# A change to a kernel

A Trainium2 kernel in raw Bass. Each change is traced through the code before it is run; then its result is given, and at the end why.

## The inputs

From the reference program:

~~~python
kernel_name = 'mk_sandwich_d2_jaxref_r4_773f9b'
~~~

The reference program's inputs, by name, type and shape:

~~~text
L0_attn_hidden_states: float32 [4, 512, 512]
L0_attn_in_proj_w: float32 [1024, 512]
L0_attn_gate_proj_w: float32 [1024, 512]
L0_attn_out_proj_w: float32 [512, 1024]
L0_attn_conv_weight: float32 [1024, 4]
L0_attn_conv_bias: float32 [1024]
L0_attn_dt_w: float32 [16, 64]
L0_attn_dt_b: float32 [16]
L0_attn_A_log: float32 [16, 64]
L0_attn_B: float32 [16, 64]
L0_attn_C: float32 [16, 64]
L0_attn_D: float32 [16, 64]
L0_ffn_gate_weight: float32 [8, 512]
L0_ffn_gate_up_weights: float32 [8, 704, 512]
L0_ffn_down_weights: float32 [8, 512, 352]
L0_ffn_shared_gate_up: float32 [1408, 512]
L0_ffn_shared_down: float32 [512, 704]
L1_attn_Wq: float32 [512, 2048]
L1_attn_Wk: float32 [512, 2048]
L1_attn_Wv: float32 [512, 2048]
L1_attn_Wa: float32 [512, 16]
L1_attn_ba: float32 [16]
L1_attn_Wb: float32 [512, 16]
L1_attn_bb: float32 [16]
L1_attn_Wg: float32 [512, 2048]
L1_attn_Wo: float32 [2048, 512]
L1_attn_qcw: float32 [2048, 4]
L1_attn_qcb: float32 [2048]
L1_attn_kcw: float32 [2048, 4]
L1_attn_kcb: float32 [2048]
L1_attn_vcw: float32 [2048, 4]
L1_attn_vcb: float32 [2048]
L1_attn_ln_w: float32 [128]
L1_attn_ln_b: float32 [128]
L1_ffn_switch_w: float32 [8, 262144]
L1_ffn_switch_b: float32 [8]
L1_ffn_w1: float32 [8, 32, 32]
L1_ffn_b1: float32 [8, 32]
L1_ffn_w2: float32 [8, 32, 32]
L1_ffn_b2: float32 [8, 32]
L1_ffn_w3: float32 [512, 512]
L1_ffn_b3: float32 [512]
~~~

## The kernel

This version passes the check below. Parts that the changes do not touch are left out, as marked.

~~~python
from contextlib import ExitStack
import concourse.bass as bass
from concourse import mybir
from concourse.alu_op_type import AluOpType as ALU
ACT = mybir.ActivationFunctionType
AX = mybir.AxisListType
F32 = mybir.dt.float32
U32 = mybir.dt.uint32
I32 = mybir.dt.int32
P = 128
DM = 512
KD = DM // P
NB = 4
SEQ = 512
TPB = SEQ // P
NT = NB * TPB
# ... lines 17 to 19 left out
TAPS = 4
# ... lines 21 to 32 left out
NH = 16
DH = 128
HG = 4
# ... lines 36 to 44 left out
KEPT = [NB - 2, NB - 1]
AHEAD = 5
class Program:
# ... lines 48 to 55 left out
    def swdge_sem(self, name):
        return self.lasting.enter_context(self.nc.semaphore(name))
# ... lines 58 to 75 left out
    c["ident"] = pr.sb(stack, "ident", [P, P])
# ... lines 77 to 95 left out
def phase_ssm(pr, con, XT, s_gu0, early):
# ... lines 97 to 99 left out
    T1 = TAPS - 1
    RS = 15
    with ExitStack() as st:
# ... lines 103 to 126 left out
        pj, dtp = early[0:2], early[2:4]
# ... lines 128 to 140 left out
        conv_step = sem("conv_step")
# ... lines 142 to 192 left out
        def _(e):
            e.memset(con["eps"][:, :], EPS).then_inc(made, 1)
            e.memset(con["ones"][:, :], 1.0).then_inc(made, 1)
            e.memset(con["ident"][:, :], 0.0).then_inc(made, 1)
# ... lines 197 to 217 left out
        def _(e):
# ... lines 219 to 229 left out
            def project_in(m):
# ... lines 231 to 233 left out
                elif m >= 2:
                    e.wait_ge(conv_step, (m - 1) * T1)
# ... lines 236 to 239 left out
            def project_gate(m):
# ... lines 241 to 247 left out
                for k in range(KD):
                    mm = e.matmul(gate_bank(m)[:, :], w_gate[:, k, c * P:(c + 1) * P], XT[:, b, k, :],
                                  start=(k == 0), stop=(k == KD - 1))
                mm.then_inc(gt_ready, 1)
            def step_size(m):
# ... lines 253 to 256 left out
                elif m == HT + 3:
                    e.wait_ge(conv_step, m * T1)
                elif m >= 2 * HT + 2:
                    e.wait_ge(pos_done, m - 1)
                elif m >= HT and step_bank(m) is not yo[m % 2]:
                    e.wait_ge(pos_done, m - 3)
                e.matmul(step_bank(m)[:, :], dt_mat[:, c, :], xc[:, c, :], start=True, stop=True).then_inc(dt_ready, 1)
            def out(b, t, lo, hi):
                if lo == 0 and b * TPB + t >= 2:
                    e.wait_ge(y_free, b * TPB + t - 1)
                elif lo == 0 and t == 0:
                    e.wait_ge(gt_free, 2 * HT + 2)
                elif lo == 0:
                    e.wait_ge(conv_step, (2 * HT + 3) * T1)
# ... lines 271 to 278 left out
            for c in range(TPB):
# ... lines 280 to 282 left out
                for k in range(KD):
                    mm = e.transpose(turned0[c % 2][:, k, :], yn[:, c, k * P:(k + 1) * P], con["ident"][:, :])
# ... lines 285 to 332 left out
            def shared_up(b, dst, col, n):
                for k in range(KD):
                    e.matmul(dst[0:n, :], s_gu0[:, k, col:col + n], XT[:, b, k, :], start=(k == 0), stop=(k == KD - 1))
# ... lines 336 to 340 left out
            e.wait_ge(conv_step, NB * CT * T1)
            shared_up(0, pj[0], lo, width)
# ... lines 343 to 352 left out
            shared_up(1, pj[1], lo, width)
# ... lines 354 to 358 left out
        def _(e):
            def turn_tile(i, c):
                e.wait_ge(turn_ready, i * TPB + c + 1)
                e.activation(XT[:, i % NB, :, c * P:(c + 1) * P], turned[:, :, :], ACT.Copy).then_inc(xt_done, 1)
# ... lines 363 to 365 left out
            def first(m):
# ... lines 367 to 370 left out
                e.activation(conv[:, c % 2, :], in_bank(m)[:, :], ACT.Identity, bias=conv_b[:, c:c + 1],
                             scale=conv_w[:, c, TAPS - 1:TAPS]).then_inc(tap_done, 1)
# ... lines 373 to 376 left out
            def silu(m):
                c = m % CT
                e.wait_ge(conv_step, (m + 1) * T1)
# ... lines 380 to 383 left out
            def step_size(m):
# ... lines 385 to 389 left out
                e.activation(s, z, ACT.Abs, bias=dt_b[:, c:c + 1]).then_inc(soft_step, 1)
                e.activation(pos[:, c % 2, :], z, ACT.Relu, bias=dt_b[:, c:c + 1]).then_inc(pos_done, 1)
# ... lines 392 to 394 left out
                e.activation(s, s, ACT.Ln, bias=1.0).then_inc(soft_step, 1)
# ... lines 396 to 401 left out
            def take_y(b, t):
# ... lines 403 to 405 left out
                e.activation(y[:, t, :], yo[t % 2][:, :], ACT.Copy, scale=0.5).then_inc(y_free, 1)
            def root_first(c):
                e.wait_ge(means, c + 1)
                e.activation(ve[:, c:c + 1], mv[:, c, 1:2], ACT.Ln, bias=con["eps"][:, :]).then_inc(ln0_done, 1)
                e.wait_ge(ln0_done, c + 1)
                e.activation(rs[:, c:c + 1], ve[:, c:c + 1], ACT.Exp, scale=-0.5).then_inc(rstd0_done, 1)
            def turn_first(c):
                e.wait_ge(turn_ready, c + 1)
                e.activation(XT[:, 0, :, c * P:(c + 1) * P], turned0[c % 2][:, :, :], ACT.Copy).then_inc(xt_done, 1)
# ... lines 415 to 427 left out
            for h in range(NH2):
                m = HT * h
                e.preload_act_table_set("silu_and_others")
                first(m)
                for i in range(1, HT):
                    first(m + i)
# ... lines 434 to 461 left out
            def root(v, c):
                at = ve if v == 0 else rt
                e.wait_ge(last_mean[v], c + 1)
                e.activation(at[:, c:c + 1], mv[:, c, 1:2], ACT.Ln, bias=con["eps"][:, :]).then_inc(last_ln[v], 1)
# ... lines 466 to 488 left out
        def _(e):
# ... lines 490 to 533 left out
            def taps(m):
                c = m % CT
                e.wait_ge(tap_done, m + 1)
                for s in range(1, TAPS):
                    if s > 1:
                        e.wait_ge(conv_step, m * T1 + s - 1)
                    o = conv[:, c % 2, s:SEQ]
                    e.scalar_tensor_tensor(o, in_bank(m)[:, 0:SEQ - s], conv_w[:, c, TAPS - 1 - s:TAPS - s], o,
                                           ALU.mult, ALU.add).then_inc(conv_step, 1)
# ... lines 543 to 587 left out
            for h in range(NH2):
# ... lines 589 to 594 left out
                elif h < NB - 1:
                    between[1] = lambda: first_norm(h + 1)
                for i in range(HT):
                    taps(m + i)
# ... lines 599 to 701 left out
class KeptShared:
    def __init__(self, XT, s_gu0):
        tiles = XT[:, :, :, :].rearrange("p b k s -> p (b k) s")
        self.w_dn = tiles[:, NB * KD - NSH * len(FT):, :].rearrange("p (i f) d -> p i f d", i=NSH)
        gated = s_gu0[:, :, :].rearrange("p k f -> p (k f)")[:, 0:len(KEPT) * SEQ]
# ... lines 707 to 710 left out
        spare = s_gu0[:, :, :].rearrange("p k f -> p (k f)")[:, len(KEPT) * SEQ:len(KEPT) * SEQ + len(FT) * DM]
# ... lines 712 to 722 left out
def phase_moe_shared(pr, con, XT, w_gu, gu_loaded, rt, s_gu0, rows_in, kept, early):
    nc, io = pr.nc, pr.io
    NF = NSH * len(FT)
    with ExitStack() as st:
# ... lines 727 to 732 left out
        hs = [sb(f"hs{i}", [P, SEQ]) for i in range(2)]
        act = sb("act", [P, NF + NB - 1, SEQ])
        gate_rows = sb("gate_rows", [NE, NB, SEQ])
# ... lines 736 to 831 left out
        def _(e):
            def gate_logits(b):
                e.wait_ge(rows_copied, b + 1)
                for c in range(TPB):
                    mm = e.transpose(logits[:, b * TPB + c, :], gate_rows[:, b, c * P:(c + 1) * P], con["ident"][0:NE, 0:NE])
# ... lines 837 to 840 left out
                for dst, mask in ((earlier, "before"), (in_tile, "ones")):
                    mm = e.matmul(dst, con[mask][:, :], t["key"][:, :, :], start=True, stop=True)
                mm.then_inc(counts_ready, 1)
            def up(s):
# ... lines 845 to 851 left out
                for dst, col, ready in ((g_of(s), lo, g_ready), (u_of(s), FE + lo, u_ready)):
                    n = width + NE if f == GATED and ready is u_ready else width
                    for k in range(KD):
                        mm = e.matmul(dst[0:n, :], s_gu[:, k, col:col + n], XT[:, b, k, :],
# ... lines 856 to 861 left out
            def downs(b):
# ... lines 863 to 884 left out
            downs(0)
            for b in range(1, NB):
                for s in of_batch(b):
                    up(s)
                if b not in KEPT:
                    downs(b)
        @block.scalar
        def _(e):
            def silus(of):
                for s in of:
# ... lines 895 to 900 left out
                    if f == GATED:
                        e.wait_ge(u_ready, s + 1)
                        e.activation(gate_rows[:, s, :], u_of(s)[GW:GW + NE, :], ACT.Copy).then_inc(rows_copied, 1)
            def copies(b):
                for c in range(TPB):
                    e.wait_ge(y_ready, TPB * b + c + TPB + 1)
                    e.wait_ge(y_stored[c % 2], 16 * (TPB // 2 * b + c // 2) + 16)
                    e.activation(y[c % 2][:, :], y_ps[c][:, :], ACT.Copy).then_inc(y_copied, 1)
# ... lines 909 to 1035 left out
def phase_moe_experts(pr, con, w_gu, gu_loaded, rt, rows_in, kept):
    nc, io = pr.nc, pr.io
    NF = len(FT)
    with ExitStack() as st:
# ... lines 1040 to 1048 left out
        g_ps, u_ps = two(ps, "g", [P, SEQ]), two(ps, "u", [P, SEQ])
# ... lines 1050 to 1123 left out
        def _(e):
            def turn_rows(t, par, half):
                e.wait_ge(x_loaded[par], 16 * half + 16)
                for k in range(KD):
                    mm = e.transpose(xt_ps[:, k, :], x[par][:, k * P:(k + 1) * P], con["ident"][:, :])
# ... lines 1129 to 1146 left out
            def tile(t, par, half):
# ... lines 1148 to 1166 left out
                for f, (lo, width) in enumerate(FT):
                    mm = e.transpose(at_ps[0:width, f, :], act[par][:, lo:lo + width], con["ident"][:, :])
# ... lines 1169 to 1174 left out
        def _(e):
            e.preload_act_table_set("silu_and_others")
            def copy_xT(t, par):
                e.wait_ge(xt_ready, t + 3)
                e.activation(xT[par][:, :, :], xt_ps[:, :, :], ACT.Copy).then_inc(xt_done, 1)
            def copy_y(t, par, half):
                e.wait_ge(y_ready, t + 1)
                e.wait_ge(y_stored[par], 16 * half + 16)
                e.activation(y[par][:, :], y_ps[par][:, :], ACT.Copy).then_inc(y_copied, 1)
# ... lines 1184 to 1203 left out
class DeltaInput:
    def __init__(self, pr, stack):
        sb = lambda n, s: pr.sb(stack, "c_" + n, s)
        self.w = {m: sb("w_" + m, [P, KD, HG * DH]) for m in "gkqv"}
        self.conv_t = [sb(f"conv_t{i}", [P, 3, HG, TAPS + 1]) for i in range(2)]
        self.heads = {m: sb(f"{m}T0", [P, HG, SEQ]) for m in "kq"}
        self.heads["v"] = sb("vT", [P, HG, SEQ])
        self.xs0 = sb("xs0", [P, KD, SEQ])
        self.conv = sb("conv", [P, 4, SEQ])
# ... lines 1213 to 1221 left out
def phase_moe_out(pr, con, XT, rt, tab, first, kept):
    nc, io = pr.nc, pr.io
    T1 = TAPS - 1
    UNITS = 3 * HG
    PJ = 3
    with ExitStack() as st:
# ... lines 1228 to 1239 left out
        w_ab, bias = sb("w_ab", [P, KD, 2 * NH]), sb("bias", [P, 2 * NH])
        z, soft = sb("z", [P, NT, 2 * NH]), sb("soft", [P, NT, 2 * NH])
        log_decay, log_beta = sb("log_decay", [P, NG, NB, TPB, HG]), sb("log_beta", [P, NG, NB, TPB, HG])
        from_middle = sb("from_middle", [P, P])
        cum, cum_rows = (yn[:, i, 0:2 * P].rearrange("p (k m) -> p k m", m=P) for i in range(2))
        cum0, row0 = soft[:, TPB, 0:TPB * HG], soft[0:TPB * HG, NT - TPB:, :].rearrange("q j m -> q (j m)")
        turned = [pr.ps(st, f"o_ps_tp{i}", [P, KD, P]) for i in range(2)]
        z_ps = pr.ps(st, "o_ps_z", [P, NT, 2 * NH])
# ... lines 1248 to 1253 stand in the diff
        picked_loaded = [[pr.swdge_sem(f"o_picked_loaded{i}{c}") for c in range(TPB)] for i in range(2)]
        half_sum, y_done = sem("half_sum"), sem("y_done")
        y_stats, y_means, y_ln_done, y_rstd, y_offset = sem("y_stats"), sem("y_means"), sem("y_ln_done"), sem("y_rstd"), sem("y_offset")
        x_stats, x_means, x_ln_done, x_rstd, x_offset = sem("x_stats"), sem("x_means"), sem("x_ln_done"), sem("x_rstd"), sem("x_offset")
        y_normed, x_new, x_normed = sem("y_normed"), sem("x_new"), sem("x_normed")
# ... lines 1259 to 1263 left out
        pj_ready, tap_done, conv_step, silu_done = sem("pj_ready"), sem("tap_done"), sem("conv_step"), sem("silu_done")
        z0_done, soft0_step, logs0_done, gain0_done = sem("z0_done"), sem("soft0_step"), sem("logs0_done"), sem("gain0_done")
        cum0_ready, cum0_copied, row0_ready, row0_copied, row0_stored = (sem(n) for n in ("cum0_ready", "cum0_copied", "row0_ready", "row0_copied", "row0_stored"))
        G0_loaded, G0_masked, G0_biased, not_yet_made = sem("G0_loaded"), sem("G0_masked"), sem("G0_biased"), sem("not_yet_made")
        delta_loaded = sem("delta_loaded")
        down_ready, down_copied = sem("down_ready"), sem("down_copied")
        downs = [(b, c) for b in KEPT for c in range(TPB)]
        kept_sum = {b: tile for b, tile in zip(KEPT, (first.conv, first.xs0))}
        shared_sum = lambda b, c: kept_sum[b][:, c, :] if b in KEPT else shared[b][:, c, :]
        block = st.enter_context(nc.Block())
        dest = lambda u: first.heads["kqv"[u // HG]][:, u % HG, :]
        @block.sync
        def _(e):
# ... lines 1277 to 1282 left out
            e.dma_start(bias[:, :], io["b_ab"].partition_broadcast(P)).then_inc(ab_loaded, 16)
            e.dma_start(first.conv_t[0][:, :, :, :], io["conv_t"][0]).then_inc(taps_loaded, 16)
            e.dma_start(first.w["k"][:, :, :], io["w_k"][0]).then_inc(w_loaded["k"], 16)
            load(1)
            for m in "qv":
                e.dma_start(first.w[m][:, :, :], io["w_" + m][0]).then_inc(w_loaded[m], 16)
            for b in range(NB):
# ... lines 1290 to 1292 left out
                e.dma_start(io["xt_d"][b], XT[:, b, :, :]).then_inc(xt_stored, 16)
# ... lines 1294 to 1296 left out
                if b == 0:
                    e.dma_start(first.conv_t[1][:, :, :, :], io["conv_t"][0]).then_inc(delta_loaded, 16)
                if b == 1:
                    e.wait_ge(down_ready, len(downs))
                    e.dma_start(first.w["g"][:, :, :], io["w_g"][0]).then_inc(delta_loaded, 16)
                if b == 2:
                    e.wait_ge(row0_copied, 1)
                    e.dma_start(io["cum0_d"], row0).then_inc(row0_stored, 16)
# ... lines 1305 to 1311 left out
                    e.dma_start(first.xs0[:, :, :], io["xt_d"][0]).then_inc(delta_loaded, 16)
# ... lines 1313 to 1339 left out
        def _(e):
            def down(i):
                b, c = downs[i]
                if i >= PJ:
                    e.wait_ge(down_copied, i - PJ + 1)
                order = [GATED] + UNGATED
                for f in order:
                    width = FT[f % len(FT)][1]
                    mm = e.matmul(pj[i % PJ][:, :], kept.act(b, f)[0:width, c * P:(c + 1) * P], kept.w_dn[0:width, f // len(FT), f % len(FT), :],
                                  start=(f == order[0]), stop=(f == order[-1]))
                mm.then_inc(down_ready, 1)
            def turn(b):
                for c in range(TPB):
# ... lines 1353 to 1356 left out
                    for k in range(KD):
                        mm = e.transpose(turned[c % 2][:, k, :], xn[:, c, k * P:(k + 1) * P], con["ident"][:, :])
                    mm.then_inc(turn_ready, 1)
            def gate_logits(b):
# ... lines 1361 to 1364 left out
                for c in range(TPB):
                    for k in range(KD):
                        mm = e.matmul(z_ps[:, b * TPB + c, :], XT[:, b, k, c * P:(c + 1) * P], w_ab[:, k, :],
                                      start=(k == 0), stop=(k == KD - 1))
                mm.then_inc(z_ready, 1)
            def unit(u):
                m, h = "kqv"[u // HG], u % HG
                if h == 0:
# ... lines 1373 to 1384 stand in the diff
                e.wait_ge(middle_made, 1)
                e.wait_ge(logs0_done, 2)
                e.matmul(cum_ps[0][:, 0:TPB * HG], from_middle[:, :], log_decay[:, 0, 0, :, :].rearrange("p c h -> p (c h)"),
# ... lines 1388 to 1423 stand in the diff
            mm.then_inc(rows_ready, 1)
        @block.scalar
        def _(e):
            def scale(b, src, dst, mv_ready, mv, ln, rs, nb, ln_done, rstd, offset, normed):
                e.wait_ge(mv_ready, TPB * (b + 1))
                e.activation(ln[:, :], mv[:, :, 1], ACT.Ln, bias=con["eps"][:, :]).then_inc(ln_done, 1)
# ... lines 1430 to 1433 left out
                for c in range(TPB):
                    e.activation(dst[:, c, :], src[:, c, :], ACT.Identity, bias=nb[:, c:c + 1], scale=rs[:, c:c + 1]).then_inc(normed, 1)
# ... lines 1436 to 1443 left out
            def take_turned(b):
                for c in range(TPB):
                    e.wait_ge(turn_ready, b * TPB + c + 1)
                    e.activation(XT[:, b, :, c * P:(c + 1) * P], turned[c % 2][:, :, :], ACT.Copy).then_inc(xt_done, 1)
            def tap(u):
                m, h = u // HG, u % HG
# ... lines 1450 to 1456 stand in the diff
                e.activation(dest(u), dest(u), ACT.Silu).then_inc(silu_done, 1)
            def take_down(i):
                b, c = downs[i]
                e.wait_ge(down_ready, i + 1)
                e.activation(kept_sum[b][:, c, :], pj[i % PJ][:, :], ACT.Copy).then_inc(down_copied, 1)
            def soft_plus(of, done, step):
# ... lines 1463 to 1467 left out
                e.activation(soft[:, of, :], soft[:, of, :], ACT.Ln, bias=1.0).then_inc(step, 1)
# ... lines 1469 to 1474 left out
            take_down(5)
            take_down(6)
            take_turned(0)
            scale_y(1)
            take_down(7)
# ... lines 1480 to 1504 stand in the diff
            e.preload_act_table_set("natural_log_exp_and_others")
            tap(9)
# ... lines 1507 to 1519 stand in the diff
        def _(e):
            def means(b, src, ready, stats, st_, mv_ready, mv):
                for c in range(TPB):
                    ready(c)
                    e.bn_stats(st_[:, c, :], src[:, c, :]).then_inc(stats, 1)
# ... lines 1525 to 1530 left out
            def sums(b):
                i = b % 2
                weight = lambda k, c: rt.weight[:, k, b * TPB + c:b * TPB + c + 1]
                if b in KEPT:
                    e.wait_ge(down_copied, TPB * KEPT.index(b) + TPB)
# ... lines 1536 to 1545 left out
            def residual(b):
                e.wait_ge(x_loaded[b % 2], 16 * (b // 2 + 1))
                for c in range(TPB):
                    e.wait_ge(y_normed, TPB * b + c + 1)
                    e.tensor_tensor(x[b % 2][:, c, :], x[b % 2][:, c, :], yn[:, c, :], ALU.add).then_inc(x_new, 1)
                means(b, x[b % 2], lambda c: e.wait_ge(x_new, TPB * b + c + 1), x_stats, x_st, x_means, x_mv)
            def taps(u):
                m, h = u // HG, u % HG
                e.wait_ge(tap_done, u + 1)
                for s in range(1, TAPS):
# ... lines 1556 to 1562 stand in the diff
            of_group = lambda a, g, of: a[:, :, of + g * HG:of + (g + 1) * HG]
            as_rows = lambda t, g: t[:, g].rearrange("p b c h -> p (b c) h")
            e.tensor_scalar(from_middle[:, :], con["upto"][:, :], con["upto"][:, P // 2 - 1:P // 2], None, ALU.subtract).then_inc(middle_made, 1)
            for b in range(2):
                sums(b)
                y_shift(b)
                residual(b)
                x_shift(b)
            sums(2)
            y_shift(2)
# ... lines 1573 to 1584 stand in the diff
                e.scalar_tensor_tensor(table[:, 0, 0, :, :], z[:, 0:TPB, of_heads], 0.0, soft[:, 0:TPB, of_heads],
# ... lines 1586 to 1599 stand in the diff
            taps(9)
            e.wait_ge(soft_step, 3)
            for i, table in enumerate((log_decay, log_beta)):
                for g in range(NG):
                    e.scalar_tensor_tensor(as_rows(table, g), of_group(z, g, NH * i), 0.0, of_group(soft, g, NH * i),
                                           ALU.min, ALU.subtract).then_inc(logs_done, 1)
            taps(10)
            taps(11)
# ... lines 1608 to 1612 left out
def phase_moe(pr, con, XT, rt, s_gu0, kept, early, banks):
    with ExitStack() as weights:
# ... lines 1615 to 1617 left out
        phase_moe_shared(pr, con, XT, w_gu, gu_loaded, rt, s_gu0, rows_in, kept, early)
        banks.close()
        phase_moe_experts(pr, con, w_gu, gu_loaded, rt, rows_in, kept)
def gate_tables(pr, stack):
# ... lines 1622 to 1625 left out
    tab["xs1"] = pr.sb(stack, "c_xs1", [P, KD, SEQ])
    return tab
def phase_delta(pr, con, XT, tab, given):
    nc, io = pr.nc, pr.io
    HC = HG * DH
    H4 = [P, HG, P]
    NR = NG * NB
    TAP_STEPS = TAPS - 1
    KEY_SCALE = DH ** -0.5
# ... lines 1635 to 1642 left out
    with ExitStack() as st:
# ... lines 1644 to 1646 left out
        w, conv_t = given.w, given.conv_t
        in_XT = [XT[:, b, :, :].rearrange("p c (h m) -> p c h m", h=HG) for b in range(NB)]
        ln_w, ln_b = sb("ln_w", [P, DH]), sb("ln_b", [P, DH])
        xs = [given.xs0, tab["xs1"]]
        heads = [given.heads, {m: sb(f"{m}T1", [P, HG, SEQ]) for m in "kq"}]
        heads[1]["v"] = given.heads["v"]
        gates = [sb(f"gate{i}", [P, TPB, HG, DH]) for i in range(2)]
        conv = given.conv
        gain, before, upto, whole = ([tab[k][:, r // NB, r % NB] for r in range(NR)] for k in ("gain", "decay_before", "decay_upto", "decay_all"))
# ... lines 1656 to 1659 left out
        kd = sb("kd", [P, TPB - 1, HG, DH])
        S = sb("S", [P, HG, DH])
        err = sb("err", [P, HG, DH])
# ... lines 1663 to 1674 left out
        pj = [ps(f"pj{i}", [P, SEQ]) for i in range(2)]
        kk_ps, kq_ps, d_ps, z_ps, r_ps, t_ps = (ps(k, [P, SEQ]) for k in ("kk", "kq", "d", "z", "r", "t"))
        by_head = lambda bank: bank[:, :].rearrange("p (h m) -> p h m", h=HG)
        kk, kq, d4, z4, r4, t4 = (by_head(x) for x in (kk_ps, kq_ps, d_ps, z_ps, r_ps, t_ps))
        gate_bank = lambda xb, i: z_ps if i == 1 else pj[(xb + i) % 2]
# ... lines 1680 to 1687 left out
        bank_of = [[pj[(s + u + (u > HG + 1)) % 2] for u in range(CONVS)] for s in range(2)]
# ... lines 1689 to 1703 left out
        conv_step = sem("conv_step")
# ... lines 1705 to 1731 left out
        ahead_bank = [pj[n % 2] for n in range(AHEAD)]
# ... lines 1733 to 1739 left out
        def _(e):
# ... lines 1741 to 1747 left out
            def load_round(q):
                e.dma_start(xs[q % 2][:, :, :], io["xt_d"][q % NB]).then_inc(xs_loaded[q % 2], 16)
                e.dma_start(conv_t[q % 2][:, :, :, :], io["conv_t"][q // NB]).then_inc(ct_loaded[q % 2], 16)
# ... lines 1751 to 1760 left out
            for r in range(NR):
# ... lines 1762 to 1771 left out
                if r + 2 < NR:
                    e.wait_ge(gp_ready, TPB * r + TPB)
                    e.wait_ge(conv_step, TAP_STEPS * (CONVS * (r + 1) + 2))
# ... lines 1775 to 1809 left out
        def _(e):
            for s, k in ((conv_step, (CONVS + 2) * TAP_STEPS), (silu_done, CONVS + 4), (ot_done, 2), (ot_stored, 16),
# ... lines 1812 to 1869 left out
        def _(e):
            def unit(q, xb, u, halves_=(0, 1), xs_at=None, ks=None):
                for half in halves_:
                    if half == 0:
                        if u == 0:
                            e.wait_ge(xs_loaded[xb], xs_at)
                        if u % HG == 0:
                            e.wait_ge(w_ready["kqv"[u // HG]], q + 1)
                        if u == HG - 1:
                            e.wait_ge(kd_done, (TPB - 1) * q)
                        elif u == HG:
                            e.wait_ge(g_copied, TPB * q)
                        elif u == HG + 1:
                            e.wait_ge(A_done, TPB * q)
                        elif u == HG + 2:
                            e.wait_ge(g_copied, TPB * q - 1)
                        elif u == HG + 3:
                            e.wait_ge(conv_step, TAP_STEPS * (CONVS * q + u))
                        else:
                            e.wait_ge(conv_step, TAP_STEPS * (CONVS * q + u + 1))
                    for k in ks or range(half * KD // 2, (half + 1) * KD // 2):
                        mm = e.matmul(bank_of[xb][u][:, :], w["kqv"[u // HG]][:, k, (u % HG) * DH:(u % HG + 1) * DH], xs[xb][:, k, :],
                                      start=(k == 0), stop=(k == KD - 1))
                mm.then_inc(pj_ready, 1) if k == KD - 1 else None
            def gate_piece(r, xb, i, last):
                if i == 0:
# ... lines 1896 to 1898 left out
                    e.wait_ge(conv_step, TAP_STEPS * (CONVS * (r + 1) + (2 if last else 4)))
                elif i == 1:
# ... lines 1901 to 1904 left out
                else:
                    e.wait_ge(g_copied, TPB * r + i - 1)
                    if i == TPB - 1 and not last:
                        e.wait_ge(conv_step, TAP_STEPS * (CONVS * (r + 1) + 5))
# ... lines 1909 to 1911 left out
            def out_part(n, of):
                for h in of:
                    if h == 0:
                        e.wait_ge(ahead_loaded[n], 16)
                        if n == 0:
                            e.wait_ge(conv_step, TAP_STEPS * (CONVS * (NR - 1) + CONVS + 1))
                        elif n < 3:
# ... lines 1919 to 1927 left out
            def turn_out(q, c):
# ... lines 1929 to 1931 left out
                for h in range(HG):
                    mm = e.transpose(d4[:, h, :], o[:, c, h, :], con["ident"][:, :])
                mm.then_inc(ot_ready, 1)
            def a_round(r, buf, half, last=False):
                qT, kT, vT = (heads[buf][m] for m in "qkv")
                chunk = lambda a, h, c: a[:, h, c * P:(c + 1) * P]
                def next_unit(u, halves_=(0, 1)):
                    if not last:
                        unit(r + 1, 1 - buf, u, halves_, 16 * half + 16)
# ... lines 1941 to 1946 left out
                for c in range(TPB):
# ... lines 1948 to 1950 left out
                    elif after_first(r):
# ... lines 1952 to 1961 left out
                    if c < TPB - 1:
                        if c > 0:
                            e.wait_ge(kd_done, r * (TPB - 1) + c)
                        for h in range(HG):
                            mm = e.transpose(r4[:, h, :], chunk(kT, h, c), con["ident"][:, :])
# ... lines 1967 to 1975 left out
                for c in range(TPB):
# ... lines 1977 to 1979 left out
                    for h in range(HG):
                        mm = e.transpose(t4[:, h, :], chunk(vT, h, c), con["ident"][:, :])
# ... lines 1982 to 1984 left out
                    elif c == 2:
# ... lines 1986 to 1997 left out
                def r_blocks():
# ... lines 1999 to 2003 left out
                    if not last:
                        e.wait_ge(conv_step, TAP_STEPS * (CONVS * (r + 1) + HG + 2))
# ... lines 2006 to 2055 left out
                for c in range(TPB):
# ... lines 2057 to 2081 left out
                    if c == 0 and not last:
                        e.wait_ge(conv_step, TAP_STEPS * (CONVS * (r + 1) + 2 * HG))
# ... lines 2084 to 2108 left out
        def _(e):
# ... lines 2110 to 2112 left out
            def tap(q, buf, u, ct_at):
                m, h = u // HG, u % HG
                if u == 0:
                    e.wait_ge(ct_loaded[buf], ct_at)
                e.wait_ge(pj_ready, CONVS * q + u + 1)
                e.wait_ge(silu_done, CONVS * q + u + 1)
                e.activation(conv[:, u % 4, :], bank_of[buf][u][:, :], ACT.Identity, bias=conv_t[buf][:, m, h, TAPS:TAPS + 1],
                             scale=conv_t[buf][:, m, h, TAPS - 1:TAPS]).then_inc(tap_done, 1)
            def silu(q, buf, u):
                e.wait_ge(conv_step, TAP_STEPS * (CONVS * q + u + 3))
                e.activation(heads[buf]["kqv"[u // HG]][:, u % HG, :], conv[:, u % 4, :], ACT.Silu).then_inc(silu_done, 1)
            def store(n, dst):
                e.wait_ge(ot_ready, n + 1)
                e.wait_ge(ot_stored, 16 * n + 16)
                e.activation(oT[:, :, :], d4, ACT.Copy).then_inc(ot_done, 1)
                e.wait_ge(ot_done, n + 3)
                e.dma_start(dst, oT[:, :, :]).then_inc(ot_stored, 16)
            def norm_root(q):
                step = q * RSTD_STEPS
                e.wait_ge(o_mean, NM * q + NM)
                e.activation(o_ve[:, :], o_mv[:, :, 1], ACT.Ln, bias=con["eps"][:, :]).then_inc(o_rstd, 1)
                e.wait_ge(o_rstd, step + 1)
                e.activation(o_rs[:, :], o_ve[:, :], ACT.Exp, scale=-0.5).then_inc(o_rstd, 1)
            def norm_apply(q, c):
                if c == 0:
                    e.wait_ge(o_rstd, (q + 1) * RSTD_STEPS)
                for h in range(HG):
                    i = c * HG + h
                    e.activation(o[:, c, h, :], o[:, c, h, :], ACT.Identity, bias=o_nb[:, i:i + 1],
                                 scale=o_rs[:, i:i + 1]).then_inc(o_normed, 1)
            def keep(n):
                e.wait_ge(ahead_ready, n + 1)
                e.activation(given.kept_out(n), ahead_bank[n][:, :], ACT.Copy).then_inc(ahead_kept, 1)
            ot_round = io["ot_d"].rearrange("g b c p h m -> (g b) c p h m")
            def a_round(r, buf, half, last=False):
                next_tap = lambda u: None if last else tap(r + 1, 1 - buf, u, 16 * half + 16)
# ... lines 2149 to 2158 left out
                if after_first(r):
                    tap(r, buf, CONVS - 1, None)
                for c in range(TPB):
# ... lines 2162 to 2167 left out
                    for q in range(TPB):
                        on_q = slice(32 * q, 32 * q + 32)
                        e.activation(corners[on_q, c, :, :], negL[on_q, c, :, on_q], ACT.Copy).then_inc(corner_cut, 1)
# ... lines 2171 to 2186 left out
                for c in range(TPB - 1):
# ... lines 2188 to 2190 left out
                    e.activation(negv[:, c], t4, ACT.Copy, scale=-1.0).then_inc(v_done, 1)
# ... lines 2192 to 2195 left out
                e.activation(negv[:, TPB - 1], t4, ACT.Copy, scale=-1.0).then_inc(v_done, 1)
# ... lines 2197 to 2199 left out
                def spread(dst, src, q, done):
                    on_q = slice(32 * q, 32 * q + 32)
                    e.activation(dst[on_q, :, :, on_q].rearrange("p c h m -> p (c h) m"),
                                 src[on_q].rearrange("p c h m -> p (c h) m"), ACT.Copy).then_inc(done, 1)
# ... lines 2204 to 2209 left out
                for b, (up, down) in enumerate(zip(even_of, odd_of)):
                    e.wait_ge(zl_ready, 4 * r + b + 1)
                    e.activation(Z[down, :, :, up], z_block[b][down], ACT.Copy).then_inc(zl_done, 1)
# ... lines 2213 to 2218 left out
                e.activation(T[odd_of[0], :, :, even_of[0]], t_block[odd_of[0]], ACT.Copy).then_inc(tl_done, 1)
                e.wait_ge(rl_ready, 4 * r + 2)
                e.activation(R[even_of[1], :, :, odd_of[1]], r_block[1][even_of[1]], ACT.Copy).then_inc(rb_done, 1)
# ... lines 2222 to 2224 left out
                for p in range(PAIRS):
                    e.wait_ge(zl_ready, 4 * r + 3 + p)
                    e.activation(Z[lower_half, 2 * p:2 * p + 2, :, upper_half], z_pair[p][lower_half], ACT.Copy).then_inc(zl_done, 1)
# ... lines 2228 to 2231 left out
                for c in range(TPB):
                    n = r * TPB + c
                    e.wait_ge(err_ready, n + 1)
                    e.activation(err[:, :, :], z4, ACT.Copy, scale=-1.0).then_inc(err_done, 1)
# ... lines 2236 to 2258 left out
        def _(e):
# ... lines 2260 to 2271 left out
            def taps(q, buf, u, ct_at):
                m, h = u // HG, u % HG
                if u == 0:
                    e.wait_ge(ct_loaded[buf], ct_at)
                e.wait_ge(tap_done, CONVS * q + u + 1)
                for s in range(1, TAPS):
                    if s > 1:
                        e.wait_ge(conv_step, (CONVS * q + u + 2) * TAP_STEPS + s - 1)
                    oc = conv[:, u % 4, s:SEQ]
                    e.scalar_tensor_tensor(oc, bank_of[buf][u][:, 0:SEQ - s], conv_t[buf][:, m, h, TAPS - 1 - s:TAPS - s], oc,
                                           ALU.mult, ALU.add).then_inc(conv_step, 1)
# ... lines 2283 to 2324 left out
            def norm_part(q, c):
                if c == 0:
                    norm_mean(q)
                elif c == TPB - 1:
                    norm_offset(q)
            def a_round(r, buf, half, last=False):
                next_taps = lambda u: None if last else taps(r + 1, 1 - buf, u, 16 * half + 16)
                for c in range(TPB):
# ... lines 2333 to 2343 left out
                    if after_first(r):
                        if c == 0:
                            taps(r, buf, CONVS - 1, None)
# ... lines 2347 to 2407 left out
def phase_out(pr, con, XT, given):
# ... lines 2409 to 2411 left out
    with ExitStack() as st:
# ... lines 2413 to 2445 left out
        h_ps = [ps(f"h{i}", [P, SEQ]) for i in range(2)]
        o_ps = [ps(f"o{i}", [P, SEQ]) for i in range(2)]
# ... lines 2448 to 2542 left out
        def _(e):
# ... lines 2544 to 2554 left out
            def turn(n):
# ... lines 2556 to 2558 left out
                for k in range(KD):
                    mm = e.transpose(turned[:, k, :], xn[n % 2][:, k * P:(k + 1) * P], con["ident"][:, :])
# ... lines 2561 to 2566 left out
            def hidden_layer(b, dc):
# ... lines 2568 to 2575 left out
                for i, rows_ in enumerate(half_rows):
                    e.matmul(h_ps[i][:, :], w1_pair[b % 3][rows_].rearrange("p j k f -> p (j k f)"), XT[rows_, b, dc, :],
# ... lines 2578 to 2589 left out
            def last_layer(b, c, of=range(KD)):
                m = TPB * b + c
                if of[0] == 0:
                    if m < 2:
                        e.wait_ge(y_normed, NT - 1 + m)
                    elif m < TPB:
                        e.wait_ge(z_added, m - 1)
                    elif m == TPB:
# ... lines 2598 to 2658 left out
        def _(e):
            def take_turned(n):
                e.wait_ge(turn_ready, n + 1)
                e.activation(XT[:, n // TPB, :, n % TPB * P:(n % TPB + 1) * P], turned[:, :, :], ACT.Copy).then_inc(xt_done, 1)
            def scale(n, dst, src, means, mv, ln_done, ln, rstd, rs, offset, nb, normed):
                e.wait_ge(means, n + 1)
                e.activation(ln[:, :], mv[:, 1:2], ACT.Ln, bias=con["eps"][:, :]).then_inc(ln_done, 1)
# ... lines 2666 to 2669 left out
                e.activation(dst, src, ACT.Identity, bias=nb[:, 0:1], scale=rs[:, 0:1]).then_inc(normed, 1)
# ... lines 2671 to 2682 left out
            def gelus(b, of):
                for dc in of:
                    for i in range(2):
# ... lines 2686 to 2689 left out
                        e.activation(hidden[:, dc % 2, i, :], h_ps[i][:, :], ACT.Gelu, bias=b1_sel[:, b:b + 1]).then_inc(gelu_done, 1)
            def scale_z(b):
                e.wait_ge(z_step, Z_STEPS * (b + 1))
                for c in range(TPB):
                    e.activation(z[b % 2][c][:, :], z[b % 2][c][:, :], ACT.Identity, bias=z_nb[:, c:c + 1], scale=z_rs[:, c:c + 1]).then_inc(z_normed, 1)
            def scale_last(c):
                b = NB - 1
                e.wait_ge(z_means, TPB * b + c + 1)
                e.activation(z_t[:, c:c + 1], z_mv[:, c, 1:2], ACT.Ln, bias=con["eps"][:, :]).then_inc(z_ln_done, 1)
# ... lines 2699 to 2702 left out
                e.activation(z[b % 2][c][:, :], z[b % 2][c][:, :], ACT.Identity, bias=z_nb[:, c:c + 1], scale=z_rs[:, c:c + 1]).then_inc(z_normed, 1)
# ... lines 2704 to 2733 left out
        def _(e):
# ... lines 2735 to 2759 left out
            def residual(n):
                xc = x[n % TPB][:, :]
                e.wait_ge(x_loaded[n % TPB], 16 * (n // TPB + 1))
                e.wait_ge(y_normed, n + 1)
                e.tensor_tensor(xc, xc, yn[n % 2][:, :], ALU.add).then_inc(x_new, 1)
                e.wait_ge(x_new, n + 1)
                statistics(n, xc, x_stats, x_st, x_means, x_mv)
# ... lines 2767 to 2790 left out
            def choose(b):
# ... lines 2792 to 2805 left out
                def by_block(dst, first, second, step):
                    e.wait_ge(route, step)
                    e.tensor_scalar(dst, t[first][:, 0, :], odd_block[:, 0:1], None, ALU.mult).then_inc(route, 1)
# ... lines 2809 to 2940 left out
def program(nc, io):
# ... lines 2942 to 2950 left out
    with pr.lasting as lasting:
        con = constants(pr, lasting)
        XT = pr.sb(lasting, "XT", [P, NB, KD, SEQ])
# ... lines 2954 to 3028 left out
~~~

## The check

Each version is built for the chip and then run in the instruction-level simulator with its race detector on. The run must end, and the outputs must be finite and agree with the reference within bounds. A version can fail by a data race, a semaphore race, a deadlock, NaN or inf, wrong values, a read of memory that it has not written, or a refusal by the build. The simulator fills memory that was never written with NaN and refuses most reads of bytes that still belong to an earlier tile.

## Change 1, to the kernel above

~~~diff
--- before.py
+++ after.py
@@ -1248,6 +1248,8 @@
         cum_pairs = [pr.ps(st, f"o_ps_cum{i}", [P, 2, NT * NH]) for i in range(2)]
         cum_ps = [cum_pairs[i][:, k, :] for i in range(2) for k in range(2)]
         pj = [pr.ps(st, f"o_ps_pj{i}", [P, SEQ]) for i in range(PJ)]
+        unit_ps = [cum_pairs[1][:, :, :].rearrange("p k m -> p (k m)")] + [pj[i][:, :] for i in range(PJ)]
+        row0_ps = cum_ps[1][0:TPB * HG, 0:P]
         shared_loaded, x_loaded = [sem(f"shared_loaded{i}") for i in range(2)], [sem(f"x_loaded{i}") for i in range(2)]
         w_loaded = {m: sem(f"w_{m}_loaded") for m in "kqv"}
         taps_loaded, ab_loaded = sem("taps_loaded"), sem("ab_loaded")
@@ -1373,12 +1375,12 @@
                     e.wait_ge(w_loaded[m], 16)
                 if u == 0:
                     e.wait_ge(xt_done, TPB)
-                if u >= PJ:
-                    e.wait_ge(conv_step, T1 * (u - PJ + 1))
-                elif u == 0:
-                    e.wait_ge(down_copied, len(downs))
+                if u >= len(unit_ps):
+                    e.wait_ge(conv_step, T1 * (u - len(unit_ps) + 1))
+                elif u > 0:
+                    e.wait_ge(down_copied, len(downs) - 2 + min(u, 2))
                 for k in range(KD):
-                    mm = e.matmul(pj[u % PJ][:, :], first.w[m][:, k, h * DH:(h + 1) * DH], XT[:, 0, k, :],
+                    mm = e.matmul(unit_ps[u % len(unit_ps)], first.w[m][:, k, h * DH:(h + 1) * DH], XT[:, 0, k, :],
                                   start=(k == 0), stop=(k == KD - 1))
                 mm.then_inc(pj_ready, 1)
             def first_cum():
@@ -1388,36 +1390,38 @@
                          start=True, stop=True).then_inc(cum0_ready, 1)
             def first_row():
                 e.wait_ge(cum0_copied, 1)
-                e.transpose(cum_ps[2][0:TPB * HG, 0:P], cum0, con["ident"][:, :]).then_inc(row0_ready, 1)
+                e.transpose(row0_ps, cum0, con["ident"][:, :]).then_inc(row0_ready, 1)
             for i in range(len(downs) - 1):
                 down(i)
             turn(0)
             down(len(downs) - 1)
             unit(0)
             unit(1)
+            unit(2)
             turn(1)
-            unit(2)
             gate_logits(0)
             unit(3)
             gate_logits(1)
+            unit(4)
             turn(2)
+            unit(5)
             first_cum()
-            unit(4)
+            unit(6)
             first_row()
-            unit(5)
+            unit(7)
             gate_logits(2)
-            unit(6)
-            unit(7)
+            unit(8)
             turn(3)
-            unit(8)
             gate_logits(3)
-            for u in range(9, UNITS):
-                unit(u)
+            unit(9)
+            unit(10)
             e.wait_ge(row0_copied, 1)
             e.wait_ge(logs_done, NG)
+            e.wait_ge(conv_step, T1 * 9)
             for dst, mask in zip(cum_ps, (from_middle, con["before"], con["upto"], con["ones"])):
                 e.matmul(dst, mask[:, :], log_decay[:, :, :, :, :].rearrange("p g b c h -> p (g b c h)"),
                          start=True, stop=True).then_inc(cum_ready, 1)
+            unit(11)
             e.wait_ge(cum_copied, 1)
             for i in range(2):
                 mm = e.transpose(turned[0][:, i, :], cum[:, i, :], con["ident"][:, :])
@@ -1450,7 +1454,7 @@
                 if u == 0:
                     e.wait_ge(taps_loaded, 16)
                 e.wait_ge(pj_ready, u + 1)
-                e.activation(dest(u), pj[u % PJ][:, :], ACT.Identity, bias=first.conv_t[0][:, m, h, TAPS:TAPS + 1],
+                e.activation(dest(u), unit_ps[u % len(unit_ps)], ACT.Identity, bias=first.conv_t[0][:, m, h, TAPS:TAPS + 1],
                              scale=first.conv_t[0][:, m, h, TAPS - 1:TAPS]).then_inc(tap_done, 1)
             def silu(u):
                 e.wait_ge(conv_step, T1 * (u + 1))
@@ -1480,25 +1484,25 @@
             scale_x(1)
             tap(0)
             tap(1)
+            tap(2)
             take_turned(1)
-            tap(2)
             scale_y(2)
             tap(3)
             scale_x(2)
+            take_turned(2)
             soft_plus(slice(0, TPB), z0_done, soft0_step)
-            take_turned(2)
+            tap(4)
+            tap(5)
             e.wait_ge(cum0_ready, 1)
             e.activation(cum0, cum_ps[0][:, 0:TPB * HG], ACT.Copy).then_inc(cum0_copied, 1)
-            tap(4)
+            tap(6)
             e.wait_ge(row0_ready, 1)
             e.activation(row0, cum_ps[2][0:TPB * HG, 0:P], ACT.Copy).then_inc(row0_copied, 1)
-            tap(5)
+            tap(7)
             scale_y(3)
-            tap(6)
-            tap(7)
+            tap(8)
             scale_x(3)
             take_turned(3)
-            tap(8)
             e.preload_act_table_set("silu_and_others")
             for u in range(2 * HG):
                 silu(u)
@@ -1507,13 +1511,13 @@
             e.wait_ge(row0_stored, 16)
             soft_plus(slice(0, NT), z_done, soft_step)
             tap(10)
-            tap(11)
             flat = lambda a: a[:, :, :, :, :].rearrange("p g b c h -> p (g b c h)")
             e.wait_ge(cum_ready, 2)
             e.activation(cum.rearrange("p i m -> p (i m)"), cum_ps[0], ACT.Copy).then_inc(cum_copied, 1)
             for i, name in enumerate(("decay_before", "decay_upto", "decay_all")):
                 e.wait_ge(cum_ready, 2 if i == 0 else 4)
                 e.activation(flat(tab[name]), cum_ps[i + 1], ACT.Exp).then_inc(tables_done, 1)
+            tap(11)
             e.wait_ge(rows_ready, 1)
             e.activation(cum_rows[:, :, :], turned[0][:, 0:2, :], ACT.Copy).then_inc(rows_copied, 1)
         @block.vector
@@ -1556,7 +1560,7 @@
                     if s > 1:
                         e.wait_ge(conv_step, T1 * u + s - 1)
                     o = dest(u)[:, s:SEQ]
-                    e.scalar_tensor_tensor(o, pj[u % PJ][:, 0:SEQ - s], first.conv_t[0][:, m, h, TAPS - 1 - s:TAPS - s], o,
+                    e.scalar_tensor_tensor(o, unit_ps[u % len(unit_ps)][:, 0:SEQ - s], first.conv_t[0][:, m, h, TAPS - 1 - s:TAPS - s], o,
                                            ALU.mult, ALU.add).then_inc(conv_step, 1)
             y_shift = lambda b: offset(b, y_mv, y_rs, y_nb, y_rstd, y_offset)
             x_shift = lambda b: offset(b, x_mv, x_rs, x_nb, x_rstd, x_offset)
@@ -1573,12 +1577,12 @@
             e.wait_ge(taps_loaded, 16)
             taps(0)
             residual(2)
-            x_shift(2)
             e.wait_ge(ab_loaded, 32)
             e.wait_ge(z_ready, 1)
             e.tensor_tensor(z[:, 0:TPB, :], z_ps[:, 0:TPB, :], bias[:, :].unsqueeze(1).to_broadcast([P, TPB, 2 * NH]), ALU.add).then_inc(z0_done, 1)
-            taps(1)
-            taps(2)
+            x_shift(2)
+            for u in range(1, 4):
+                taps(u)
             e.wait_ge(soft0_step, 3)
             for i, table in enumerate((log_decay, log_beta)):
                 of_heads = slice(NH * i, NH * i + HG)
@@ -1586,14 +1590,14 @@
                                        ALU.min, ALU.subtract).then_inc(logs0_done, 1)
             sums(3)
             y_shift(3)
-            taps(3)
             e.wait_ge(cum0_copied, 1)
             e.tensor_tensor(tab["gain"][:, 0, 0, :, :].rearrange("p c h -> p (c h)"),
                             log_beta[:, 0, 0, :, :].rearrange("p c h -> p (c h)"), cum0, ALU.subtract).then_inc(gain0_done, 1)
             taps(4)
             residual(3)
+            taps(5)
             x_shift(3)
-            for u in range(5, 9):
+            for u in range(6, 9):
                 taps(u)
             e.wait_ge(z_ready, NB)
             e.tensor_tensor(z[:, :, :], z_ps[:, :, :], bias[:, :].unsqueeze(1).to_broadcast([P, NT, 2 * NH]), ALU.add).then_inc(z_done, 1)
~~~

### Trace

**1. Hunks in order.**
- 1248: adds `unit_ps`, four views: `cum_pairs[1]` flattened to [P, 512], then `pj[0..2]`. Adds `row0_ps = cum_ps[1][0:16, 0:P]`.
- 1373: unit's reuse wait goes from depth 3 to 4; `down_copied` waits become per unit; the matmul goes to `unit_ps[u % 4]`.
- 1388: the row transpose writes `row0_ps`; units, turns and logits are reordered; a wait `conv_step` 27 precedes the cum matmuls; `unit(11)` follows them.
- 1450: tap reads `unit_ps`.
- 1480, 1507: scalar order changes; the row copy moves behind `tap(6)`, and `tap(11)` behind the table exponentials.
- 1556: taps read `unit_ps`.
- 1573, 1586: vector order of `x_shift(2)`, the z add, `taps(1..5)`.

**2. Shapes and banks.** NT·NH = 16·16 = 256, so a pair is [P, 2, 256], 512 fp32, one 2 KiB bank. The list runs over i then k: `cum_ps[0]` and `[1]` are `cum_pairs[0]` halves 0 and 1; `cum_ps[2]` and `[3]` are `cum_pairs[1]` halves 0 and 1. Slots: units 0, 4, 8 in `cum_pairs[1]`; 1, 5, 9 in pj0; 2, 6, 10 in pj1; 3, 7, 11 in pj2. The operands remain a PE output and ACT/DVE inputs in PSUM, with one PSUM input per vector instruction: legal. No allocation grows.

**3. Do the first units overwrite uncopied downs?** There are 8 downs, i % 3: pj0 has 0, 3, 6; pj1 has 1, 4, 7; pj2 has 2, 5. `unit(1)` waits 8-2+1 = 7, covering down 6. `unit(2)` and `unit(3)` wait 8. `unit(0)` needs none, since no earlier printed access in this phase uses `cum_pairs[1]`. The line `down_copied, len(downs) - 2 + min(u, 2)` closes it.

**4. Reuse of the slots.** `unit(4)` waits conv_step 3 (taps(0)); `unit(8)` 15 (taps(4)); `unit(11)` 24 (taps(7)). Each taps waits `tap_done, u + 1`, so the scalar reader is covered too. Before the cum matmuls overwrite `cum_pairs[1]`, `conv_step, T1 * 9` = 27 covers taps(8). Correct to the last trip.

**5. Does the order deadlock?** PE runs units 0–2, turn(1), logits(0), unit(3), logits(1), unit(4), turn(2), unit(5). Scalar runs tap(0–2), take_turned(1), scale_y(2), tap(3), scale_x(2), take_turned(2), soft_plus, tap(4), tap(5). Vector does residual(2), z0, `x_shift(2)`, taps(1..3). scale_x(2) needs residual(2), which precedes; `unit(5)` needs taps(1), behind `x_shift(2)`, which needs scale_x(2), behind tap(3), whose unit is already issued. `first_cum` needs logs0, after taps(3) and soft_plus; soft_plus needs z0 and turn(2), both earlier. No cycle.

Later: tap(7) needs `unit(7)` at conv_step 12, taps(3), which precedes sums(3). scale_y(3) follows tap(7). y_shift(3), gain0, taps(4) follow, then `unit(8)` and tap(8). scale_x(3) needs residual(3), which does not need tap(8). `x_shift(3)` sits behind taps(5), whose tap is done. At the end, tap(9), soft_plus (z_done after taps(8)), tap(10), the cum copies, tap(11): logs precede taps(10), so the cum matmuls do not need tap(11). `unit(11)` follows them. No cycle in the printed lines. The waits of `gate_logits` and `turn` are partly left out.

**6. Where does the row transpose land, and who reads it?** Writer: `e.transpose(row0_ps, cum0, con["ident"][:, :]).then_inc(row0_ready, 1)`, that is, `cum_pairs[0]` half 1. Reader on scalar: `e.activation(row0, cum_ps[2][0:TPB * HG, 0:P], ACT.Copy).then_inc(row0_copied, 1)`, an unchanged line, and `cum_ps[2]` is `cum_pairs[1]` half 0. These are different banks. The transposed row is read by nobody before the cum matmuls replace it.

**7. What does that reader find?** `cum_pairs[1]` is `unit_ps[0]`. Scalar has passed tap(4), so pj_ready ≥ 5 and `unit(4)` has written all 128 partitions × 512 columns. The bytes are written and finite: the first 16 channels of query head 0's projection (u = 4, "kqv"[1], h = 0) at 128 positions. It is therefore no NaN read.

**8. Is that read a race with `unit(8)` or a bank conflict with taps(4)?** `unit(8)` waits conv_step 15, so taps(4). On vector, `y_shift(3)` stands before taps(4), and takes `y_rstd`, incremented by `scale_y(3)`, which scalar issues after the row copy and tap(7). The Trainium skill states that ScalarE's queue is strict FIFO. So the copy precedes taps(4) and `unit(8)`. The body of `offset` is left out; its argument `y_rstd` points to that wait. Vector's taps(3) may overlap the copy, but it reads pj2, another bank. PE meanwhile may write pj2 for `unit(7)`, also another bank. With this chain the read is ordered on each side, though a detector that does not take ACT order as completion order might object.

**9. Does the wrong row reach an output?** `row0` is stored by `e.dma_start(io["cum0_d"], row0)`. Names such as `G0_loaded`, `G0_masked` and `G0_biased` indicate a reload of that row for the decay matrix of the first round. The lines that load it are left out, but `cum0_d` has no other evident purpose. Query projections in place of cumulative log decays alter the first group's first batch and the state carried on. Magnitudes of order one under a masked exponential would stay finite, most likely; overflow is less likely.

**10. First cum and bank sharing.** `first_row` writes the bank holding `cum0`'s source, after `cum0_copied`; the transpose runs before any other reader of that bank. The cum matmuls wait `row0_copied`. Clean.

**11. Forecast.** The certain fault is the reader left at `cum_ps[2]` while the writer moved to `row0_ps`: ordered, initialised, but another tensor's values on every schedule. Wrong finite outputs are expected. A race report on that same read against `unit(8)` is the second possibility, non-finite decay the third.

Verdict before the run: it gives wrong values (chance of passing: 4 in 100).

### Result

The version produced NaN or inf.

~~~text
NonfiniteError: dt.float32@c_G_set:[[2048, 128], [1, 512]]_acted has 286 nonfinite elements, 0.4364013671875%
~~~

## Trying a fix

Steps 6 and 7 found this fault: the row transpose writes `row0_ps`, yet the scalar copy still reads `cum_ps[2]`, which holds projections of `unit(4)`. Stored to `cum0_d`, they likely feed the decay factors in `c_G_set`, where an exponential overflow would give the 286 nonfinite elements. The copy has to read `row0_ps`.

~~~diff
--- before.py
+++ after.py
@@ -1498,5 +1498,5 @@
             tap(6)
             e.wait_ge(row0_ready, 1)
-            e.activation(row0, cum_ps[2][0:TPB * HG, 0:P], ACT.Copy).then_inc(row0_copied, 1)
+            e.activation(row0, row0_ps, ACT.Copy).then_inc(row0_copied, 1)
             tap(7)
             scale_y(3)
~~~

Writer and reader now share one view, ordered by `row0_ready`, and the cum matmuls wait for `row0_copied`, so the stored row is again the cumulative log decay. The patch adds no semaphore count and no space. The remaining risk is a second fault that the early stop hid. Chance of passing: 88 in 100.

The patched version passed the check.

The run confirms the one-line repair for the whole checked program; the patched version was not run on a chip. It cures the fault: the copy takes the bytes that the transpose wrote. It adds no wait and keeps every part of the change. That `cum0_d` feeds `c_G_set` through an exponential is a guess at left-out lines. No other printed reader of the row needs mending, and no single hunk of the change is proven alone.

## Why change 1 failed

A semaphore orders two accesses but does not make them name the same bytes: `row0_ready` was honoured while the copy read another bank. The rule that decides the case is the code's own list order in `cum_ps`. Before the change both lines spelled `cum_ps[2]`, and no unit wrote that bank. A chip would also copy the wrong bank; the wrong row is certain from the code, while an overflow there was not run.

The trace in hindsight. Steps 6 and 7 found the real cause. Step 9 went wrong: "Magnitudes of order one under a masked exponential would stay finite, most likely; overflow is less likely." It assumed the size of the projections, with no printed scale for `w_k`, `w_q` or the inputs. What was printed pointed the other way: `cum0` is a cumulative log decay, and the cum tables are fed to `ACT.Exp`, so an unbounded value replaced one in the log domain. That makes overflow a leading possibility, though the printed lines could not settle the choice between wrong values and a nonfinite result. Step 11 and the verdict carried the same assumption and ranked nonfinite decay third, behind a race report.

Step 8's remark that a detector might object to the read was not borne out: the failing run ended in nonfinite values, and the passing run says nothing of that read, which the patch removed. Its clause that `taps(3)` may overlap the copy is false. Vector runs `taps(3)` before the writes that raise `logs0_done`, and the copy waits for `row0_ready`, which follows `first_cum` and so `logs0_done`. This only makes the read better ordered.

The bank sums of step 2 recount correctly. The trace named no second definite fault, and the patched version passed with the rest of the change in place, which agrees with the finding of no cycle in step 5.

To carry over. When a change moves a writer to another view or buffer, look for every reader still using the old one; and if the stray value may feed an exponential of log decays, rank overflow beside wrong values.
